# A change to a kernel

A Trainium2 kernel in Tile for eight cores. Each change is traced through the code before it is run; then its result is given, and at the end why.

## The inputs

From the reference program:

~~~python
kernel_name = 'mk_hybrid_d1_jaxref_r8_c76305'
~~~

The reference program's inputs, by name, type and shape, before any split over the cores:

~~~text
L0_attn_a_x: bfloat16 [4, 1024, 128]
L0_attn_a_Wq: bfloat16 [128, 128]
L0_attn_a_bq: bfloat16 [128]
L0_attn_a_Wk: bfloat16 [128, 128]
L0_attn_a_bk: bfloat16 [128]
L0_attn_a_Wv: bfloat16 [128, 128]
L0_attn_a_bv: bfloat16 [128]
L0_attn_a_Wo: bfloat16 [128, 128]
L0_attn_a_bo: bfloat16 [128]
L0_attn_a_layerscale: bfloat16 [128]
L0_attn_b_Wq: bfloat16 [128, 1024]
L0_attn_b_Wk: bfloat16 [128, 1024]
L0_attn_b_Wv: bfloat16 [128, 1024]
L0_attn_b_Wo: bfloat16 [1024, 128]
L0_ffn_ln_g: bfloat16 [128]
L0_ffn_ln_b: bfloat16 [128]
L0_ffn_router_w: bfloat16 [128, 8]
L0_ffn_eg: bfloat16 [8, 128]
L0_ffn_eb: bfloat16 [8, 128]
L0_ffn_W1: bfloat16 [8, 128, 512]
L0_ffn_b1: bfloat16 [8, 512]
L0_ffn_W2: bfloat16 [8, 128, 512]
L0_ffn_b2: bfloat16 [8, 512]
L0_ffn_Wo: bfloat16 [8, 512, 128]
L0_ffn_bo: bfloat16 [8, 128]
~~~

## The kernel

This version passes the check below. Parts that the changes do not touch are left out, as marked.

~~~python
import math
import concourse.bass as bass
import concourse.tile as tile
import concourse.dve_ops as dops
from concourse import mybir
from concourse.hw_specs import get_activation_tables
from concourse.replica_groups import get_hbm_peer
F32 = mybir.dt.float32
BF = mybir.dt.bfloat16
FP16 = mybir.dt.float16
ALU = mybir.AluOpType
ACT = mybir.ActivationFunctionType
AX = mybir.AxisListType
PSUM = bass.MemoryType.PSUM
EPS = 1e-5
LN_EXP_SET = list(get_activation_tables("TRN2")).index("natural_log_exp_and_others")
def input_shard_spec():
    return {"L0_attn_a_x": (("core_a", "core_b"), None, None)}
class K:
    pass
def rsqrt(nc, c, out, var, n):
    nc.vector.tensor_scalar(out, var, EPS, None, ALU.add)
    nc.gpsimd.tensor_tensor(out, out, c.nhalf[:, 0:n], ALU.pow)
def stats(nc, pool, src, n, tag):
    st = pool.tile([128, n, 6], F32, name=f"st_{tag}", tag=f"st_{tag}")
    mv = pool.tile([128, n, 2], F32, name=f"mv_{tag}", tag=f"mv_{tag}")
    for i in range(n):
        nc.vector.bn_stats(st[:, i, :], src(i))
    for i in range(n):
        nc.vector.bn_aggr(mv[:, i, :], st[:, i, :])
    return mv
def ln_stats(nc, c, pool, src, n, tag):
    mv = stats(nc, pool, src, n, tag)
    rs = pool.tile([128, n], F32, name=f"rs_{tag}", tag=f"rs_{tag}")
    rsqrt(nc, c, rs[:], mv[:, :, 1], n)
    return mv, rs
def eye(nc, t, n=128):
    nc.gpsimd.memset(t, 0.0)
    nc.gpsimd.affine_select(out=t, in_=t, compare_op=ALU.not_equal, fill=1.0,
                            base=0, pattern=[[-1, n]], channel_multiplier=1)
def consts(nc, c, pool):
    c.idh = pool.tile([128, 128], FP16, name="idh")
    eye(nc, c.idh[:])
    c.cen = pool.tile([128, 128], FP16, name="cen")
    nc.vector.tensor_scalar(c.cen[:], c.idh[:], 1.0 / 128, None, ALU.subtract)
    c.nhalf = pool.tile([128, 16], F32, name="nhalf")
    nc.vector.memset(c.nhalf[:], -0.5)
    c.one = pool.tile([128, 16], F32, name="one")
    nc.vector.memset(c.one[:], 1.0)
    c.onesb = pool.tile([128, 128], BF, name="onesb")
    nc.vector.memset(c.onesb[:], 1.0)
def consts2(nc, c, pool):
    c.idb = pool.tile([128, 128], BF, name="idb")
    nc.gpsimd.tensor_copy(c.idb[:], c.idh[:])
    c.id32 = pool.tile([128, 128], F32, name="id32")
    nc.gpsimd.tensor_copy(c.id32[:], c.idh[:])
    c.ind = pool.tile([128, 32], BF, name="ind")
    nc.gpsimd.memset(c.ind[:], 1.0)
    for k in range(2):
        nc.gpsimd.affine_select(out=c.ind[:, 16 * k:16 * k + 16], in_=c.ind[:, 16 * k:16 * k + 16], compare_op=ALU.is_ge, fill=0.0,
                                base=7, pattern=[[8, 16]], channel_multiplier=-1)
    c.m0 = pool.tile([128, 8, 16], F32, name="m0")
    nc.gpsimd.memset(c.m0[:], 1.0)
    nc.gpsimd.memset(c.m0[:, :, 0:1], 0.0)
    c.rr, c.d1 = [], []
    for k in range(2):
        c.rr.append(pool.tile([128, 8, 16], F32, name=f"rr{k}"))
        c.d1.append(pool.tile([128, 8, 16], F32, name=f"d1{k}"))
        nc.gpsimd.memset(c.rr[k][:], 0.0)
        nc.gpsimd.memset(c.d1[k][:], 0.0)
    c.sel = pool.tile([128, 8, 128], BF, name="sel")
    nc.gpsimd.tensor_copy(c.sel[:].rearrange("p g (j r) -> p (g j) r", r=8), c.idb[:, :, None].to_broadcast([128, 128, 8]))
def attn_a(tc, nc, c, ins, par, g):
    P = "L0_attn_a_"
    x = ins[P + "x"]
    with tc.tile_pool(name="aa", bufs=1) as p, tc.tile_pool(name="aaps", bufs=1, space=PSUM) as pp:
        xb = p.tile([128, 8, 128], BF, name="xb")
        W4 = p.tile([128, 4, 128], BF, name="W4")
        nc.sync.dma_start(out=xb[:, 0:4, :], in_=x[0, bass.ds(par * 512, 512), :].rearrange("(p i) d -> p i d", i=4))
        for j, n in enumerate(("Wq", "Wk", "Wv", "Wo")):
            nc.scalar.dma_start(out=W4[:, j, :], in_=ins[P + n][:, :])
        nc.sync.dma_start(out=xb[:, 4:8, :], in_=x[0, bass.ds((1 - par) * 512, 512), :].rearrange("(p i) d -> p i d", i=4))
        bcol = p.tile([128, 5], BF, name="bcol")
# ... lines 84 to 86 left out
        sg = p.tile([128, 1], F32, name="sg")
        nc.scalar.activation(sg[:], c.one[:, 0:1], ACT.Sqrt)
        epst = p.tile([128, 1], F32, name="epst")
        nc.vector.memset(epst[:], EPS)
        nlog = p.tile([128, 1], F32, name="nlog")
        nc.vector.memset(nlog[:], -math.log(1024.0))
        ws = p.tile([128, 3], F32, name="ws")
        nc.vector.tensor_reduce(ws[:], W4[:, 0:3, :], AX.X, ALU.add)
        cv = p.tile([128, 3], F32, name="cv")
        nc.vector.tensor_sub(cv[:], bcol[:, 0:3], ws[:])
        nc.vector.tensor_scalar(cv[:], cv[:], 1.0 / 128, None, ALU.mult)
        b32 = p.tile([128, 2], F32, name="b32")
        nc.vector.tensor_copy(b32[:], bcol[:, 3:5])
        Wc = p.tile([128, 4, 128], FP16, name="Wc")
# ... lines 101 to 103 left out
        wps = pp.tile([128, 4, 128], F32, name="wps", tag="t2")
        for j in range(4):
            nc.tensor.matmul(wps[:, j, :], Wc[:, j, :], c.cen[:] if j < 2 else c.idh[:], start=True, stop=True)
        WT = p.tile([128, 4, 128], FP16, name="WT")
        nc.scalar.copy(WT[:], wps[:])
        st = p.tile([128, 8, 6], F32, name="st")
        mv = p.tile([128, 8, 2], F32, name="mv")
        rs = p.tile([128, 8], F32, name="rs")
        xn = p.tile([128, 8, 128], FP16, name="xn")
        xnT = p.tile([128, 8, 128], FP16, name="xnT")
        for h in range(2):
# ... lines 115 to 123 left out
            tp = pp.tile([128, 4, 128], FP16, name="tp", tag=("t", "w2")[h])
# ... lines 125 to 129 left out
        dbo = p.tile([128, 128], FP16, name="dbo")
        nc.gpsimd.tensor_scalar(dbo[:], c.idh[:], b32[:, 0:1], b32[:, 1:2], ALU.mult, ALU.mult)
        qk = p.tile([128, 3, 512], FP16, name="qk")
        sq = p.tile([128, 3, 512], BF, name="sq")
        qps = pp.tile([128, 4, 128], F32, name="qps", tag="w", bufs=2)
        for i in range(4):
            nc.tensor.matmul(qps[:, i, :], xnT[:, i, :], WT[:, 0, :], start=True, stop=True)
        qt = p.tile([128, 4, 128], FP16, name="qt")
        nc.scalar.copy(qt[:], qps[:])
        qmv, qv = ln_stats(nc, c, p, lambda i: qps[:, i, :], 4, "q")
        qdg = p.tile([128, 4, 128], FP16, name="qdg")
        for i in range(4):
            nc.vector.tensor_scalar(qdg[:, i, :], c.idh[:], qv[:, i:i + 1], None, ALU.mult)
        v = p.tile([128, 8, 128], BF, name="v")
        kv = pp.tile([128, 8], F32, name="kv", tag="w3")
        rks = [p.tile([128, 4], F32, name=f"rk{h}") for h in range(2)]
        for h in range(2):
            kps = pp.tile([128, 512], F32, name="kps", tag="w", bufs=2)
# ... lines 148 to 155 left out
        qT = pp.tile([128, 4, 128], F32, name="qT", tag="w2")
# ... lines 157 to 159 left out
        for h in range(2):
            vp = pp.tile([128, 4, 128], F32, name="vp", tag="t2")
# ... lines 162 to 164 left out
        at = p.tile([128, 8, 512], BF, name="at")
        oT = pp.tile([128, 512], F32, name="oT", tag="w2")
        bps = pp.tile([128, 128], F32, name="bps", tag="w3")
        nc.tensor.matmul(bps[:], c.onesb[:], dbo[:], start=True, stop=True)
        nc.vector.tensor_tensor(c.x1[:], xb[:, 0:4, :], bps[:, None, :].to_broadcast([128, 4, 128]), ALU.add)
        for k in range(8):
            s = pp.tile([128, 512], F32, name="s", tag="w", bufs=2)
# ... lines 172 to 174 left out
        oTs = p.tile([128, 4, 128], BF, name="oTs")
        nc.vector.tensor_copy(oTs[:].rearrange("p a b -> p (a b)"), oT[:])
        pr = pp.tile([128, 4, 128], F32, name="pr", tag="t2")
# ... lines 178 to 180 left out
def ffn_dma(nc, c, ins, p, praw):
    P = "L0_ffn_"
    c.W1 = praw.tile([128, 8, 512], BF, name="W1")
    c.W2 = praw.tile([128, 8, 512], BF, name="W2")
    c.Wo = p.tile([128, 8, 4, 128], BF, name="Wo")
    c.e16 = p.tile([16, 128], BF, name="e16")
    nc.sync.dma_start(out=c.e16[0:8, :], in_=ins[P + "eg"][:, :])
    nc.sync.dma_start(out=c.e16[8:16, :], in_=ins[P + "eb"][:, :])
    c.b12 = p.tile([128, 2, 512], BF, name="b12")
# ... lines 190 to 192 left out
    for h in range(4):
        for t, n in ((c.W2, "W2"), (c.W1, "W1")):
            nc.sync.dma_start(out=t[:, 2 * h:2 * h + 2, :], in_=ins[P + n][2 * h:2 * h + 2].rearrange("e d h -> d e h"))
        if h == 0:
            c.rwb = p.tile([128, 8], BF, name="rwb")
            nc.sync.dma_start(out=c.rwb[:], in_=ins[P + "router_w"][:, :])
            c.gb = p.tile([1, 256], BF, name="gb")
            nc.sync.dma_start(out=c.gb[:, 0:128], in_=ins[P + "ln_g"][None, :])
            nc.sync.dma_start(out=c.gb[:, 128:256], in_=ins[P + "ln_b"][None, :])
    c.bo = p.tile([128, 128], BF, name="bo")
# ... lines 203 to 206 left out
def ffn_prep(nc, c, p, pp):
    c.rw = p.tile([128, 8], F32, name="rw")
    nc.gpsimd.tensor_copy(c.rw[:], c.rwb[:])
    c.lngb = p.tile([128, 2, 128], F32, name="lngb")
    gp = pp.tile([128, 256], F32, name="g", tag="h", bufs=6)
    nc.tensor.matmul(gp[:], c.onesb[0:1, :], c.gb[:], start=True, stop=True)
    nc.scalar.copy(c.lngb[:].rearrange("p a b -> p (a b)"), gp[:])
    t = pp.tile([128, 16], BF, name="tpe", tag="h", bufs=6)
    nc.tensor.transpose(t[:], c.e16[:], c.idb[0:16, 0:16])
    c.eT = p.tile([128, 16], F32, name="eT")
    nc.scalar.copy(c.eT[:], t[:])
    c.dT = p.tile([128, 8], F32, name="dT")
    nc.gpsimd.tensor_sub(c.dT[:], c.eT[:, 8:16], c.eT[:, 0:8])
    nc.gpsimd.tensor_scalar(c.dT[:], c.dT[:], 1.0 / 128, None, ALU.mult)
    c.b12s = p.tile([128, 2, 512], BF, name="b12s")
    nc.vector.tensor_scalar(c.b12s[:], c.b12[:], 1.0 / 128, None, ALU.mult)
    c.Wf = p.tile([128, 8, 2, 512], FP16, name="Wf")
def fold_weights(nc, c, p, pp):
    A = p.tile([128, 8, 128], FP16, name="A")
    for e in range(8):
        nc.gpsimd.tensor_scalar(A[:, e, :], c.idh[:], c.eT[:, e:e + 1], c.dT[:, e:e + 1], ALU.mult, ALU.add)
    for e in range(8):
        for j, W in ((1, c.W2), (0, c.W1)):
            w = pp.tile([128, 512], F32, name="wf", tag="h", bufs=6)
            nc.tensor.matmul(w[:], A[:, e, :], W[:, e, :], start=True, stop=False)
            nc.tensor.matmul(w[:], c.idb[:, e:e + 1].to_broadcast([128, 128]), c.b12s[:, j, :], start=False, stop=True)
            nc.scalar.copy(c.Wf[:, e, j, :], w[:])
def ffn(tc, nc, c, xin, xout, n, g):
    with tc.tile_pool(name=f"ff{n}", bufs=1) as p, tc.tile_pool(name=f"ffp{n}", bufs=1, space=PSUM) as pp:
        warm = p.tile([128, 1], F32, name="warm")
# ... lines 237 to 239 left out
        mv = stats(nc, p, lambda i: xin[:, i, :], 4, "f0")
        r2 = p.tile([128, 4], F32, name="r2")
        nc.vector.tensor_scalar(r2[:], mv[:, :, 1], 1.0 + EPS, EPS * EPS, ALU.mult, ALU.add)
        nc.gpsimd.tensor_tensor(r2[:], r2[:], c.nhalf[:, 0:4], ALU.pow)
        xf = p.tile([128, 4, 128], F32, name="xf")
# ... lines 245 to 249 left out
        xh = p.tile([128, 4, 128], FP16, name="xh")
        for i in range(4):
            nc.vector.tensor_scalar(xh[:, i, :], xf[:, i, :], mv3[:, i, 0:1], rs3[:, i:i + 1], ALU.subtract, ALU.mult)
        tp2 = pp.tile([128, 4, 128], FP16, name="tp2", tag="acc")
        for i in range(4):
            nc.tensor.transpose(tp2[:, i, :], xh[:, i, :], c.idh[:])
        xT = p.tile([128, 512], FP16, name="xT")
        nc.scalar.activation(xT[:].rearrange("p (a b) -> p a b", a=4), tp2[:], ACT.Identity, bias=c.one[:, 0:1])
        tp = pp.tile([128, 4, 128], F32, name="tp", tag="y")
        for i in range(4):
            nc.tensor.transpose(tp[:, i, :], xf[:, i, :], c.id32[:])
        xfT = p.tile([128, 4, 128], F32, name="xfT")
        nc.scalar.copy(xfT[:], tp[:])
        lgp = pp.tile([128, 4, 8], F32, name="lgp", tag="y")
        for i in range(4):
            nc.tensor.matmul(lgp[:, i, :], xfT[:, i, :], c.rw[:], start=True, stop=True)
        lg = p.tile([128, 4, 8], F32, name="lg")
        nc.vector.tensor_copy(lg[:], lgp[:])
        top = p.tile([128, 4, 8], F32, name="top")
        for i in range(4):
            nc.vector.max(top[:, i, :], lg[:, i, :])
        th = p.tile([128, 4], F32, name="th")
        g2 = p.tile([128, 4], F32, name="g2")
# ... lines 273 to 275 left out
        gate = p.tile([128, 4, 8], F32, name="gate")
        m1 = p.tile([128, 4, 8], F32, name="m1")
# ... lines 278 to 283 left out
        dg = p.tile([128, 8, 4, 128], FP16, name="dg")
# ... lines 285 to 292 left out
        acc = pp.tile([128, 4, 128], F32, name="acc", tag="acc")
        def second(e, hd):
            y = pp.tile([128, 4, 128], F32, name="y", tag="y")
            nc.tensor.matmul(y[:], c.idb[:, e:e + 1].to_broadcast([128, 128]), c.bo[:, None, :].to_broadcast([128, 4, 128]), start=True, stop=False, skip_group_check=True)
            for i in range(4):
                for k in range(4):
                    nc.tensor.matmul(y[:, i, :], hd[:, k, i * 128:(i + 1) * 128], c.Wo[:, e, k, :], start=False, stop=(k == 3), skip_group_check=True)
            yc = p.tile([128, 4, 128], FP16, name="yc", tag="yc", bufs=2)
            nc.vector.tensor_scalar(yc[:], y[:], 10000.0, -10000.0, ALU.min, ALU.max)
            return yc
        def gated(e, yc):
            for i in range(4):
                nc.tensor.matmul(acc[:, i, :], dg[:, e, i, :], yc[:, i, :], start=(e == 0 and i == 0), stop=(e == 7), skip_group_check=True)
        def layer1(st, j):
            e, kk = st // 2, st % 2
            ts = []
            for k in range(2):
                t = pp.tile([128, 512], F32, name=f"h{j}", tag="h", bufs=6)
                nc.tensor.matmul(t[:], c.Wf[:, e, j, :].rearrange("p (q k) -> p k q", k=4)[:, 2 * kk + k, :], xT[:], start=True, stop=True)
                ts.append(t)
            return ts
        def clipped(h2):
            cr = p.tile([128, 2, 512], FP16, name="cr", tag="cr", bufs=2)
            for k in range(2):
                nc.scalar.copy(cr[:, k, :], h2[k][:])
            cl = p.tile([128, 2, 512], FP16, name="cl", tag="cl", bufs=3)
            nc.vector.tensor_scalar(cl[:], cr[:], 20.0, -20.0, ALU.min, ALU.max)
            return cl
        cl = clipped(layer1(0, 1))
        hd, phd, yc = None, None, None
        for st in range(16):
            e, kk = st // 2, st % 2
            if kk == 0:
                phd, hd = hd, p.tile([128, 4, 512], FP16, name="hd", tag="hd", bufs=3)
            sl = p.tile([128, 2, 512], FP16, name="sl", tag="sl", bufs=3)
# ... lines 328 to 333 left out
            if phd is not None:
                if kk == 0:
                    yc = second(e - 1, phd)
                else:
                    gated(e - 1, yc)
        prev = hd
        gated(7, second(7, prev))
        if n == 0:
            nc.vector.tensor_add(xout[:], xin[:], acc[:])
        else:
            for h in range(2):
                nc.vector.tensor_add(xout[h][:].rearrange("p (a b) -> p a b", a=2), xin[:, 2 * h:2 * h + 2, :], acc[:, 2 * h:2 * h + 2, :])
def expert_loop(tc, nc, c, p, pp, xT, dg, xin, xout):
    nc.vector.tensor_copy(xout[:], xin[:])
    with tc.For_i(0, 8, 1) as e:
        one = bass.ds(e, 1)
        hd = p.tile([128, 4, 512], FP16, name="hdl", tag="hd")
        for k in range(4):
            hs = []
            for j in range(2):
                t = pp.tile([128, 512], F32, name=f"hl{j}", tag="h", bufs=6)
                w = c.Wf[:, one, j, :].rearrange("p o (q k) -> p k (o q)", k=4)[:, k, :]
                nc.tensor.matmul(t[:], w, xT[:], start=True, stop=True)
                hs.append(t)
            cl = p.tile([128, 512], FP16, name="cll", tag="cl", bufs=2)
            nc.vector.tensor_scalar(cl[:], hs[1][:], 20.0, -20.0, ALU.min, ALU.max)
            sl = p.tile([128, 512], FP16, name="sll", tag="sl", bufs=2)
            nc.scalar.activation(sl[:], cl[:], ACT.Silu)
            nc.vector.custom_op(dops.TENSOR_MUL_SAT, out=hd[:, k, :], in0=hs[0][:], in1=sl[:], s0=10000.0, s1=-10000.0)
        y = pp.tile([128, 4, 128], F32, name="yl", tag="y")
# ... lines 364 to 367 left out
        yc = p.tile([128, 4, 128], FP16, name="ycl", tag="yc")
        nc.vector.tensor_scalar(yc[:], y[:], 10000.0, -10000.0, ALU.min, ALU.max)
        acc = pp.tile([128, 4, 128], F32, name="accl", tag="acc")
        for i in range(4):
            nc.tensor.matmul(acc[:, i, :], dg[:, one, i, :].rearrange("p o d -> p (o d)"), yc[:, i, :], start=True, stop=True)
        nc.vector.tensor_add(xout[:], xout[:], acc[:])
def weights_of(nc, c, Mv, rL, rr, d1, tmp, part=None):
    if part != 1:
        nc.vector.tensor_copy(d1[:, :, 15], rL[:, :, 15])
        nc.vector.tensor_tensor(rr[:, :, 0:15], Mv[:, :, 0:15], rL[:, :, 0:15], ALU.mult)
    if part != 0:
        nc.vector.tensor_tensor_scan(tmp[:, ::-1], rr[:].rearrange("p a b -> p (a b)")[:, ::-1],
                                     d1[:].rearrange("p a b -> p (a b)")[:, ::-1], 0.0, ALU.mult, ALU.add)
def flash(tc, nc, c, p, KT, QT, V, oT, stat, xin, xout):
    ET = mybir.EngineType
    with tc.tile_pool(name="abw", bufs=1) as pw, tc.tile_pool(name="abp1", bufs=1, space=PSUM) as pp, \
            tc.manual_schedule(engines={ET.PE, ET.Activation, ET.DVE, ET.Pool}):
        st = {}
        def S(i, t):
            if i >= 8:
                return
            if t == 0:
                st[i] = K()
                st[i].E = pw.tile([128, 2, 8, 512], BF, name="E", tag="E", bufs=3)
            s = pp.tile([128, 2, 512], F32, name="s", tag="s", bufs=2)
            for h in range(2):
                nc.tensor.matmul(s[:, h, :], KT[64 * h:64 * h + 64, i, t * 128:(t + 1) * 128],
                                 QT[64 * h:64 * h + 64, i, :], start=True, stop=True)
            st[i].s = getattr(st[i], "s", {})
            st[i].s[t] = s
        def ex(i, t):
            nc.scalar.activation(st[i].E[:, :, t, :], st[i].s[t][:], ACT.Exp, scale=0.125)
        def Lsum(i, t):
            k = st[i]
            if t == 0:
                k.L = pp.tile([128, 256], F32, name="L", tag="L")
            for h in range(2):
                for q in range(2):
                    g = 32 * (2 * h + q)
                    nc.tensor.matmul(k.L[g:g + 32, :], c.ind[:], k.E[:, h, t, q * 256:(q + 1) * 256], start=(t == 0), stop=(t == 7))
        def mx(i, t):
            k = st[i]
            if t == 1:
                k.m = pw.tile([128, 2, 512], BF, name="m", tag="m", bufs=2)
                nc.vector.tensor_tensor(k.m[:], k.E[:, :, 0, :], k.E[:, :, 1, :], ALU.max)
            elif t > 1:
                nc.vector.tensor_tensor(k.m[:], k.m[:], k.E[:, :, t, :], ALU.max)
        def tpm(k):
            k.tp = pp.tile([128, 8, 128], BF, name="tpm", tag="x", bufs=2)
            for g in range(8):
                nc.tensor.transpose(k.tp[:, g, :], k.m[:, g // 4, (g % 4) * 128:(g % 4) * 128 + 128], c.idb[:])
        def recL(k, part):
            if part == 0:
                k.lL = pw.tile([128, 256], F32, name="lL", tag="lL", bufs=2)
                nc.scalar.activation(k.lL[:], k.L[:], ACT.Ln)
            elif part == 1:
                k.lp = pp.tile([128, 2, 4, 32], F32, name="lp", tag="x", bufs=2)
                for q in range(2):
                    nc.tensor.transpose(k.lp[:, q].rearrange("p a b -> p (a b)"), k.lL[:, q * 128:(q + 1) * 128], c.id32[:])
            else:
                k.rL = pw.tile([128, 8, 16], F32, name="rL", tag="rL", bufs=2)
                nc.scalar.activation(k.rL[:].rearrange("p (g q) j -> p q g j", q=2), k.lp[:, :, :, 0:16], ACT.Exp, scale=-1.0)
        def blkmax(k):
            k.bm = pw.tile([128, 128], F32, name="bm", tag="bm", bufs=2)
            nc.vector.tensor_reduce(k.bm[:], k.tp[:].rearrange("q g (j r) -> q (g j) r", r=8), AX.X, ALU.max)
        def runmax(i, k):
            k.M = pw.tile([128, 8, 16], F32, name="M", tag="M", bufs=2)
            nc.vector.tensor_tensor_scan(k.M[:].rearrange("p a b -> p (a b)"), c.m0[:].rearrange("p a b -> p (a b)"), k.bm[:], 0.0, ALU.mult, ALU.max)
            nc.gpsimd.tensor_copy(stat[:, i, :, 0], k.M[:, :, 0])
            nc.gpsimd.tensor_copy(stat[:, i, :, 1], k.M[:, :, 15])
        def wts(i, k, part):
            if part == 0:
                k.w = pw.tile([128, 128], BF, name="w", tag="w", bufs=2)
            weights_of(nc, c, k.M, k.rL, c.rr[i % 2], c.d1[i % 2], k.w, part)
        def wtr(k):
            k.wtp = pp.tile([128, 128], BF, name="wtp", tag="x", bufs=2)
            nc.tensor.transpose(k.wtp[:], k.w[:], c.idb[:])
        def wTc(k):
            k.wT = pw.tile([128, 128], BF, name="wT", tag="wT", bufs=2)
            nc.scalar.copy(k.wT[:], k.wtp[:])
        def expand(k, h):
            wp = pp.tile([128, 4, 128], F32, name="wp", tag="x", bufs=2)
            for q in range(4):
                nc.tensor.matmul(wp[:, q, :], c.sel[:, 4 * h + q, :], k.wT[:], start=True, stop=True)
            k.wp = getattr(k, "wp", {})
            k.wp[h] = wp
        def wcopy(k, h):
            if h == 0:
                k.wsb = pw.tile([128, 2, 512], BF, name="wsb", tag="wsb", bufs=2)
            nc.scalar.copy(k.wsb[:, h], k.wp[h][:].rearrange("p a b -> p (a b)"))
        def mul(k, t, eng):
            k.P = getattr(k, "P", {})
            d = eng is nc.vector
            k.P[t] = pw.tile([128, 2, 512], FP16, name="PD" if d else "PP", tag="PD" if d else "PP", bufs=6 if d else 5)
            eng.tensor_tensor(k.P[t][:], k.E[:, :, t], k.wsb[:], ALU.mult)
        def PV(i, t):
            k = st[i]
            n = getattr(k, "n", 0)
            if n == 0:
                k.o = pp.tile([128, 512], F32, name="ops", tag="o")
            for h in range(2):
                nc.tensor.matmul(k.o[64 * h:64 * h + 64, :], V[:, t, (2 * i + h) * 64:(2 * i + h + 1) * 64], k.P[t][:, h],
                                 start=(n == 0), stop=(n == 7))
            k.n = n + 1
        def proj(y, hps):
            for hp in hps:
                for q in range(4):
                    nc.tensor.matmul(y[:, q, :], oT[:, hp, q * 128:(q + 1) * 128], c.Wob[:, hp, :], start=(hp == 0 and q == 0), stop=(hp == 7), skip_group_check=True)
        def outT(i):
            nc.scalar.copy(oT[:, i, :], st[i].o[:])
        nD = {6: 6, 7: 6}
        mulD = {8: {0: [0], 1: [1], 2: [2], 3: [3], 4: [4], 5: [5]}, 9: {0: [0, 1, 2, 3, 4, 5]}}
# ... lines 480 to 484 left out
        pin = pw.tile([128, 1], F32, name="pin")
        nc.scalar.copy(pin[:], QT[:, 0, 0:1])
        nc.scalar.add_instruction(mybir.InstLoadActFuncSet(name=nc.get_next_instruction_name(), act_func_set_id=LN_EXP_SET, ins=[], outs=[]))
        S(0, 0)
        for i in range(10):
            for t in range(8):
                if t < 7:
                    S(i, t + 1)
                else:
                    S(i + 1, 0)
                if i < 8:
                    ex(i, t)
                a, b = st.get(i - 1), st.get(i - 2)
                muls = mulD.get(i, mulD0).get(t, ()) if b is not None else ()
                if i == 8 and t == 0:
                    Lsum(7, 7)
                    mx(7, 7)
                    tpm(a)
                if 3 <= i < 9:
                    for tt in late.get(t, ()):
                        PV(i - 3, tt)
                    if t == 3:
                        outT(i - 3)
                if i == 9 and t == 0:
                    outT(6)
                if i == 9 and t == 4:
                    yb = pp.tile([128, 2, 512], F32, name="yb", tag="s", bufs=2)[:, 0, :].rearrange("p (a b) -> p a b", a=4)
                    proj(yb, range(7))
                if a is not None and t == 6:
                    expand(a, 0)
                    expand(a, 1)
                if i < 8 and t >= 3:
                    for tt in lsum.get(t, ()):
                        Lsum(i, tt)
                    mx(i, t - 1)
                if a is not None:
                    if t == 0 and i < 8:
                        Lsum(i - 1, 7)
                        mx(i - 1, 7)
# ... lines 524 to 535 left out
                    if t == 3:
                        recL(a, 2)
                        wts(i - 1, a, 0)
                elif t == 2 and i < 8:
                    mx(i, 1)
                for tt in muls:
                    if not (i == 8 and t == 1):
                        mul(b, tt, nc.vector)
                if a is not None:
# ... lines 545 to 552 left out
                    if t == 7:
                        for tt in range(nD.get(i - 1, 4), 8):
                            mul(a, tt, nc.gpsimd)
                if b is not None:
                    for tt in pvs.get(i, pvs0).get(t, ()):
                        PV(i - 2, tt)
        outT(7)
        proj(yb, [7])
        nc.vector.tensor_add(xout[:], xin[:], yb)
def flash_shifted(tc, nc, c, p, KT, QT, V, oT):
    with tc.tile_pool(name="abw2", bufs=1) as pw, tc.tile_pool(name="abp3", bufs=1, space=PSUM) as pp:
        with tc.For_i(0, 8, 1) as i:
            Kc = pw.tile([128, 1024], FP16, name="Kc", tag="Kc")
            nc.vector.tensor_copy(Kc[:], KT[:, bass.ds(i, 1), :].rearrange("p o d -> p (o d)"))
            Qc = pw.tile([128, 512], FP16, name="Qc", tag="Qc")
            nc.vector.tensor_copy(Qc[:], QT[:, bass.ds(i, 1), :].rearrange("p o d -> p (o d)"))
            Vc = pw.tile([128, 8, 128], FP16, name="Vc", tag="Vc")
            nc.vector.tensor_copy(Vc[:], V[:, :, bass.ds(i * 128, 128)])
            def scores(t, last):
                s = pp.tile([128, 2, 512], F32, name="s2", tag="s")
                for h in range(2):
                    nc.tensor.matmul(s[:, h, :], Kc[64 * h:64 * h + 64, t * 128:(t + 1) * 128],
                                     Qc[64 * h:64 * h + 64, :], start=True, stop=last, skip_group_check=True)
                return s
            mx = pw.tile([128, 2, 512], F32, name="mx2", tag="mx")
            for t in range(8):
                s = scores(t, True)
                if t == 0:
                    nc.vector.tensor_copy(mx[:], s[:])
                else:
                    nc.vector.tensor_tensor(mx[:], mx[:], s[:], ALU.max)
            mq = pw.tile([128, 8], F32, name="mq", tag="mq")
            for g in range(8):
                tp = pp.tile([128, 128], F32, name="tpf", tag="x")
                nc.tensor.transpose(tp[:], mx[:, g // 4, (g % 4) * 128:(g % 4) * 128 + 128], c.id32[:])
                nc.vector.tensor_reduce(mq[:, g:g + 1], tp[:], AX.X, ALU.max)
            mb = pw.tile([128, 8], BF, name="mb", tag="mb")
            nc.vector.tensor_scalar(mb[:], mq[:], -1.0, None, ALU.mult)
            mt = pp.tile([8, 128], BF, name="mt", tag="x")
            nc.tensor.transpose(mt[:], mb[:], c.idb[:])
            mT = pw.tile([8, 128], BF, name="mT", tag="mT")
            nc.vector.tensor_copy(mT[:], mt[:])
            E = pw.tile([128, 2, 8, 512], BF, name="E2", tag="E")
            for t in range(8):
                s = scores(t, False)
                for g in range(8):
                    nc.tensor.matmul(s[:, g // 4, (g % 4) * 128:(g % 4) * 128 + 128], c.idb[0:8, g:g + 1].to_broadcast([8, 128]), mT[:],
                                     start=False, stop=True, skip_group_check=True)
                nc.scalar.activation(E[:, :, t, :], s[:], ACT.Exp, scale=0.125)
            L = pp.tile([128, 8, 16], F32, name="L2", tag="L")
            for h in range(2):
# ... lines 604 to 606 left out
            m = pw.tile([128, 2, 512], BF, name="m2", tag="m")
            nc.vector.tensor_tensor(m[:], E[:, :, 0, :], E[:, :, 1, :], ALU.max)
            for t in range(2, 8):
                nc.vector.tensor_tensor(m[:], m[:], E[:, :, t, :], ALU.max)
            tp = pp.tile([128, 8, 128], BF, name="tpm2", tag="x")
            for g in range(8):
                nc.tensor.transpose(tp[:, g, :], m[:, g // 4, (g % 4) * 128:(g % 4) * 128 + 128], c.idb[:])
            bm = pw.tile([128, 128], F32, name="bm2", tag="bm")
            nc.vector.tensor_reduce(bm[:], tp[:].rearrange("q g (j r) -> q (g j) r", r=8), AX.X, ALU.max)
            M = pw.tile([128, 8, 16], F32, name="M2", tag="M")
            nc.vector.tensor_tensor_scan(M[:].rearrange("p a b -> p (a b)"), c.m0[:].rearrange("p a b -> p (a b)"), bm[:], 0.0, ALU.mult, ALU.max)
            rL = pw.tile([128, 8, 16], F32, name="rL2", tag="rL")
            nc.vector.tensor_scalar(rL[:], L[:], 1e-30, None, ALU.max)
            nc.vector.reciprocal(rL[:], rL[:])
            w = pw.tile([128, 128], BF, name="w2", tag="w")
            weights_of(nc, c, M, rL, c.rr[0], c.d1[0], w)
            wtp = pp.tile([128, 128], BF, name="wtp2", tag="x")
            nc.tensor.transpose(wtp[:], w[:], c.idb[:])
            wT = pw.tile([128, 128], BF, name="wT2", tag="wT")
            nc.vector.tensor_copy(wT[:], wtp[:])
            o = pp.tile([128, 512], F32, name="o2", tag="o")
            Pm = pw.tile([128, 2, 8, 512], FP16, name="Pm2", tag="Pm")
            for h in range(2):
                wp = pp.tile([128, 4, 128], F32, name="wp2", tag="x")
                for q in range(4):
                    nc.tensor.matmul(wp[:, q, :], c.sel[:, 4 * h + q, :], wT[:], start=True, stop=True)
                wsb = pw.tile([128, 512], BF, name="wsb2", tag="wsb")
                nc.vector.tensor_copy(wsb[:], wp[:].rearrange("p a b -> p (a b)"))
                nc.vector.tensor_tensor(Pm[:, h], E[:, h], wsb[:, None, :].to_broadcast([128, 8, 512]), ALU.mult)
                for t in range(8):
                    nc.tensor.matmul(o[64 * h:64 * h + 64, :], Vc[:, t, h * 64:(h + 1) * 64], Pm[:, h, t, :], start=(t == 0), stop=(t == 7))
            nc.vector.tensor_copy(oT[:, bass.ds(i, 1), :].rearrange("p o d -> p (o d)"), o[:])
def attn_b(tc, nc, c, ins, p, xin, xout):
    P = "L0_attn_b_"
    if True:
        Wq = c.Wqkv[:, 0]
        Wk = c.Wqkv[:, 1]
        Wv = c.Wqkv[:, 2]
        KT = p.tile([128, 8, 1024], FP16, name="KT")
        QT = p.tile([128, 8, 512], FP16, name="QT")
        V = p.tile([128, 8, 1024], FP16, name="V")
        with tc.tile_pool(name="ab0", bufs=1) as p0, tc.tile_pool(name="abp0", bufs=1, space=PSUM) as pp:
            gath = p0.tile([128, 2, 512], FP16, name="gath")
            passed = p.tile([1, 1], FP16, name="passed")
            mv, rs = ln_stats(nc, c, p, lambda i: xin[:, i, :], 4, "b0")
            xh = p0.tile([128, 4, 128], FP16, name="xhb")
            for i in range(4):
                nc.vector.tensor_scalar(xh[:, i, :], xin[:, i, :], mv[:, i, 0:1], rs[:, i:i + 1], ALU.subtract, ALU.mult)
            tp = pp.tile([128, 4, 128], FP16, name="tpx", tag="t")
            for i in range(4):
                nc.tensor.transpose(tp[:, i, :], xh[:, i, :], c.idh[:])
            qx = p0.tile([128, 512], FP16, name="qx")
            nc.scalar.copy(qx[:].rearrange("p (a b) -> p a b", a=4), tp[:])
            for i in range(4):
                nc.vector.tensor_copy(gath[:, bass.ds(c.par, 1), :].rearrange("d o (i m j r) -> d (o i) j m r", i=4, m=2, j=8)[:, i],
                                      tp[:, i, :].rearrange("d (j m r) -> d j m r", j=8, m=2))
            with tc.collective(replica_groups=[list(range(8))], shared_outs=[gath[:]], sems=2) as cc:
                recv, pas = cc.sems
                inc = cc.remote_sem_update_broadcast(pas).ins.remote_sem_inc()
                for arm in tc.SwitchCoreId([mybir.EngineType.Pool], n=128):
                    half = arm.logical % 2
                    peer = get_hbm_peer(arm.pa)
                    cc.remote_dma(gath[:, half, :], gath[:, half, :], remote_sem=recv, pid=peer.peer_pid,
                                  routing_id=peer.peer_routing_id, dma_engine_mask=peer.peer_dma_mask)
                cc.wait_inc(recv, 16, acquire=[gath[:]])
                cc.wait_inc(pas, inc, acquire=[passed[:]])
            xg = gath[:].rearrange("d b (t s) -> d t b s", t=8)
            xp = p0.tile([128, 8, 2, 64], FP16, name="xp")
            nc.vector.tensor_copy(xp[:], xg)
            ev = [0]
            def evac(out, in_):
                ev[0] += 1
                (nc.scalar.copy if ev[0] % 2 else nc.vector.tensor_copy)(out, in_)
            for h2 in range(4):
                ps = pp.tile([128, 2, 512], F32, name="qp", tag="qp", bufs=3)
                for k in range(2):
                    hp = 2 * h2 + k
                    nc.tensor.matmul(ps[:, k, :], Wq[:, hp * 128:(hp + 1) * 128], qx[:], start=True, stop=True)
                evac(QT[:, 2 * h2:2 * h2 + 2, :], ps[:])
            for hp in range(8):
                ps = pp.tile([128, 2, 512], F32, name="kp", tag="qp", bufs=3)
                for hb in range(2):
                    nc.tensor.matmul(ps[:, hb, :], Wk[:, hp * 128:(hp + 1) * 128], xg[:, 4 * hb:4 * hb + 4], start=True, stop=True)
                evac(KT[:, hp, :].rearrange("p (a b) -> p a b", a=2), ps[:])
            for t in range(8):
                ps = pp.tile([128, 2, 512], F32, name="vp", tag="qp", bufs=3)
                for hb in range(2):
                    nc.tensor.matmul(ps[:, hb, :], xp[:, t].rearrange("d b s -> d (b s)"), Wv[:, hb * 512:(hb + 1) * 512], start=True, stop=True)
                evac(V[:, t, :].rearrange("p (a b) -> p a b", a=2), ps[:])
        oT = p.tile([128, 8, 512], FP16, name="oT")
        stat = p.tile([128, 8, 8, 2], F32, name="stat")
        flag = p.tile([1, 1], mybir.dt.int32, name="flag")
        flash(tc, nc, c, p, KT, QT, V, oT, stat, xin, xout)
        with tc.tile_pool(name="abf", bufs=1, space=PSUM) as pp:
            ok = p.tile([128, 2], F32, name="ok")
            nc.vector.tensor_reduce(ok[:, 0:1], stat[:, :, :, 0].rearrange("p a b -> p (a b)"), AX.X, ALU.min)
            nc.vector.tensor_reduce(ok[:, 1:2], stat[:, :, :, 1].rearrange("p a b -> p (a b)"), AX.X, ALU.max)
            okb = p.tile([128, 2], BF, name="okb")
            nc.vector.tensor_scalar(okb[:, 0:1], ok[:, 0:1], 1e-20, None, ALU.is_ge)
            nc.vector.tensor_scalar(okb[:, 1:2], ok[:, 1:2], 1e20, None, ALU.is_le)
            fp = pp.tile([1, 2], F32, name="fp")
            nc.tensor.matmul(fp[:], c.onesb[:, 0:1], okb[:], start=True, stop=True)
            fs = p.tile([1, 1], F32, name="fs")
            nc.vector.tensor_reduce(fs[:], fp[:], AX.X, ALU.min)
            nc.vector.tensor_scalar(flag[:], fs[:], 127.5, None, ALU.is_lt)
    def redo():
        flash_shifted(tc, nc, c, p, KT, QT, V, oT)
        out_proj(tc, nc, c, oT, xin, xout)
    return flag, redo
def out_proj(tc, nc, c, oT, xin, xout):
    with tc.tile_pool(name="abp2", bufs=1, space=PSUM) as pp:
        y = pp.tile([128, 4, 128], F32, name="yb")
        for i in range(4):
            for hp in range(8):
                nc.tensor.matmul(y[:, i, :], oT[:, hp, i * 128:(i + 1) * 128], c.Wob[:, hp, :], start=(hp == 0), stop=(hp == 7))
        nc.vector.tensor_add(xout[:], xin[:], y[:])
def kernel(tc, ins, outs):
    nc = tc.nc
    c = K()
    out = outs[0]
    pid = nc.partition_id()
    par = pid % 2
    c.par = par
    with tc.tile_pool(name="glob", bufs=1) as g:
        consts(nc, c, g)
        c.x1 = g.tile([128, 4, 128], F32, name="x1")
        c.x2 = g.tile([128, 4, 128], F32, name="x2")
        c.Wqkv = g.tile([128, 3, 1024], BF, name="Wqkv")
        c.Wob = g.tile([128, 8, 128], BF, name="Wob")
        with tc.tile_pool(name="raw", bufs=1) as praw:
            def load_rest():
                ffn_dma(nc, c, ins, g, praw)
                for j, n in enumerate(("Wq", "Wk", "Wv")):
                    nc.sync.dma_start(out=c.Wqkv[:, j, :], in_=ins["L0_attn_b_" + n][:, :])
                nc.sync.dma_start(out=c.Wob[:], in_=ins["L0_attn_b_Wo"][:, :].rearrange("(a p) d -> p a d", p=128))
            c.load_rest = load_rest
            attn_a(tc, nc, c, ins, par, g)
            ffn(tc, nc, c, c.x1, c.x2, 0, g)
        c.x3 = g.tile([128, 4, 128], F32, name="x3")
        mine = [g.tile([128, 256], BF, name=f"mine{h}") for h in range(2)]
        every = [g.tile([128, 8, 256], BF, name=f"every{h}") for h in range(2)]
        with tc.tile_pool(name="ab", bufs=1) as p:
            flag, redo = attn_b(tc, nc, c, ins, p, c.x2, c.x1)
            ffn(tc, nc, c, c.x1, mine, 1, g)
            fv = nc.values_load(flag[0:1, 0:1], min_val=0, max_val=1)
            with tc.If(fv > 0):
                redo()
                ffn(tc, nc, c, c.x1, c.x3, 2, g)
                for h in range(2):
                    nc.vector.tensor_copy(mine[h][:].rearrange("p (a b) -> p a b", a=2), c.x3[:, 2 * h:2 * h + 2, :])
        with tc.collective(replica_groups=[list(range(8))], shared_outs=[t[:] for t in every], sems=2) as cc:
            for h in range(2):
                inc = cc.remote_dma_broadcast_einops(every[h][:], mine[h][:], remote_sem=cc.sems[h], repeat="R p f -> S p R f")
                cc.wait_inc(cc.sems[h], inc, acquire=[every[h][:]])
        ov = out[:, :, :].rearrange("b s d -> (b s) d").rearrange("(r p h i) d -> h p r (i d)", r=8, p=128, h=2)
        for h in range(2):
            (nc.sync, nc.scalar)[h].dma_start(out=ov[h], in_=every[h][:])
~~~

## The check

Each version is built for the chip and then run in the instruction-level simulator with its race detector on. The run must end, and the outputs must be finite and agree with the reference within bounds. A version can fail by a data race, a semaphore race, a deadlock, NaN or inf, wrong values, a read of memory that it has not written, or a refusal by the build. The simulator fills memory that was never written with NaN and refuses most reads of bytes that still belong to an earlier tile. Tile gives a tile its slot at its first write; tiles of one tag take their slots in the order in which the code first writes them, while other ready work may be reordered; a deadlock over slots is found when the kernel is built.

## Change 1, to the kernel above

~~~diff
--- before.py
+++ after.py
@@ -1,3 +1,4 @@
+import contextlib
 import math
 import concourse.bass as bass
 import concourse.tile as tile
@@ -378,7 +379,9 @@
     if part != 0:
         nc.vector.tensor_tensor_scan(tmp[:, ::-1], rr[:].rearrange("p a b -> p (a b)")[:, ::-1],
                                      d1[:].rearrange("p a b -> p (a b)")[:, ::-1], 0.0, ALU.mult, ALU.add)
-def flash(tc, nc, c, p, KT, QT, V, oT, stat, xin, xout):
+def i16(ap):
+    return ap.bitcast(mybir.dt.int16)
+def flash(tc, nc, c, p, KT, QT, V, oT, stat, xin, xout, defer):
     ET = mybir.EngineType
     with tc.tile_pool(name="abw", bufs=1) as pw, tc.tile_pool(name="abp1", bufs=1, space=PSUM) as pp, \
             tc.manual_schedule(engines={ET.PE, ET.Activation, ET.DVE, ET.Pool}):
@@ -410,8 +413,16 @@
             if t == 1:
                 k.m = pw.tile([128, 2, 512], BF, name="m", tag="m", bufs=2)
                 nc.vector.tensor_tensor(k.m[:], k.E[:, :, 0, :], k.E[:, :, 1, :], ALU.max)
+            elif i < 2 and t in (2, 3, 4):
+                if t == 3:
+                    k.m2 = pw.tile([128, 2, 512], BF, name="m2", tag="m2")
+                    nc.gpsimd.tensor_tensor(i16(k.m2[:]), i16(k.E[:, :, 2, :]), i16(k.E[:, :, 3, :]), ALU.max)
+                elif t == 4:
+                    nc.gpsimd.tensor_tensor(i16(k.m2[:]), i16(k.m2[:]), i16(k.E[:, :, t, :]), ALU.max)
             elif t > 1:
                 nc.vector.tensor_tensor(k.m[:], k.m[:], k.E[:, :, t, :], ALU.max)
+                if i < 2 and t == 7:
+                    nc.vector.tensor_tensor(k.m[:], k.m[:], k.m2[:], ALU.max)
         def tpm(k):
             k.tp = pp.tile([128, 8, 128], BF, name="tpm", tag="x", bufs=2)
             for g in range(8):
@@ -482,9 +493,16 @@
         pvs0 = {4: [4], 5: [0], 6: [1, 5], 7: [2]}
         late = {0: [3], 1: [6], 2: [7]}
         lsum = {3: [0, 1, 2], 4: [3], 5: [4], 6: [5], 7: [6]}
-        pin = pw.tile([128, 1], F32, name="pin")
-        nc.scalar.copy(pin[:], QT[:, 0, 0:1])
-        nc.scalar.add_instruction(mybir.InstLoadActFuncSet(name=nc.get_next_instruction_name(), act_func_set_id=LN_EXP_SET, ins=[], outs=[]))
+        nd = {0: [2, 1, 1, 1, 1, 1, 2, 1], 1: [1] * 8}
+        left = list(defer)
+        cnt = [0]
+        def deferred():
+            f, dst = left.pop(0)
+            tag = "o" if cnt[0] >= 10 or cnt[0] % 3 == 2 else "x"
+            cnt[0] += 1
+            ps = pp.tile([128, 512], F32, name="dps", tag=tag, bufs=2 if tag == "x" else 1)
+            f(ps[:])
+            return lambda: nc.vector.tensor_copy(dst, ps[:])
         S(0, 0)
         for i in range(10):
             for t in range(8):
@@ -492,8 +510,11 @@
                     S(i, t + 1)
                 else:
                     S(i + 1, 0)
+                ev = [deferred() for _ in range(nd[i][t])] if i < 2 else []
                 if i < 8:
                     ex(i, t)
+                for f in ev:
+                    f()
                 a, b = st.get(i - 1), st.get(i - 2)
                 muls = mulD.get(i, mulD0).get(t, ()) if b is not None else ()
                 if i == 8 and t == 0:
@@ -636,7 +657,13 @@
                 for t in range(8):
                     nc.tensor.matmul(o[64 * h:64 * h + 64, :], Vc[:, t, h * 64:(h + 1) * 64], Pm[:, h, t, :], start=(t == 0), stop=(t == 7))
             nc.vector.tensor_copy(oT[:, bass.ds(i, 1), :].rearrange("p o d -> p (o d)"), o[:])
-def attn_b(tc, nc, c, ins, p, xin, xout):
+def rsqrt_act(nc, c, out, var):
+    nc.scalar.activation(out, var, ACT.Ln, bias=c.epst[:])
+    nc.scalar.activation(out, out, ACT.Exp, scale=-0.5)
+def exp_table(nc, pin, src):
+    nc.scalar.copy(pin, src)
+    nc.scalar.add_instruction(mybir.InstLoadActFuncSet(name=nc.get_next_instruction_name(), act_func_set_id=LN_EXP_SET, ins=[], outs=[]))
+def attn_b(tc, nc, c, ins, p, cc, xin, xout):
     P = "L0_attn_b_"
     if True:
         Wq = c.Wqkv[:, 0]
@@ -645,34 +672,38 @@
         KT = p.tile([128, 8, 1024], FP16, name="KT")
         QT = p.tile([128, 8, 512], FP16, name="QT")
         V = p.tile([128, 8, 1024], FP16, name="V")
-        with tc.tile_pool(name="ab0", bufs=1) as p0, tc.tile_pool(name="abp0", bufs=1, space=PSUM) as pp:
-            gath = p0.tile([128, 2, 512], FP16, name="gath")
-            passed = p.tile([1, 1], FP16, name="passed")
-            mv, rs = ln_stats(nc, c, p, lambda i: xin[:, i, :], 4, "b0")
+        xp = p.tile([128, 8, 2, 64], FP16, name="xp")
+        gath = c.gath
+        with tc.tile_pool(name="ab0", bufs=1) as p0, tc.tile_pool(name="abp0", bufs=1, space=PSUM) as pp, \
+                tc.manual_schedule(engines={mybir.EngineType.Activation}):
+            xT = p0.tile([128, 512], FP16, name="xTb")
+            passed = p0.tile([1, 1], FP16, name="passed")
+            pin = p0.tile([128, 4], F32, name="pin")
+            exp_table(nc, pin[:, 0:1], xin[:, 0, 0:1])
+            mv = stats(nc, p0, lambda i: xin[:, i, :], 4, "b0")
+            rs = p0.tile([128, 4], F32, name="rsb")
+            rsqrt_act(nc, c, rs[:], mv[:, :, 1])
             xh = p0.tile([128, 4, 128], FP16, name="xhb")
             for i in range(4):
                 nc.vector.tensor_scalar(xh[:, i, :], xin[:, i, :], mv[:, i, 0:1], rs[:, i:i + 1], ALU.subtract, ALU.mult)
-            tp = pp.tile([128, 4, 128], FP16, name="tpx", tag="t")
+            tps = []
             for i in range(4):
-                nc.tensor.transpose(tp[:, i, :], xh[:, i, :], c.idh[:])
+                tp = pp.tile([128, 128], FP16, name="tpx", tag="t", bufs=2)
+                nc.tensor.transpose(tp[:], xh[:, i, :], c.idh[:])
+                nc.vector.tensor_copy(xT[:].rearrange("d (i m j r) -> d i j m r", i=4, m=2, j=8)[:, i],
+                                      tp[:].rearrange("d (j m r) -> d j m r", j=8, m=2))
+            recv, pas = cc.sems
+            for arm in tc.SwitchCoreId([mybir.EngineType.Pool], n=128):
+                half = arm.logical % 2
+                peer = get_hbm_peer(arm.pa)
+                cc.remote_dma(gath[:, half, :], xT[:], remote_sem=recv, pid=peer.peer_pid,
+                              routing_id=peer.peer_routing_id, dma_engine_mask=peer.peer_dma_mask)
+            cc.wait_inc(recv, 16, acquire=[gath[:]])
+            cc.wait_inc(pas, c.pas_inc, acquire=[passed[:]])
             qx = p0.tile([128, 512], FP16, name="qx")
-            nc.scalar.copy(qx[:].rearrange("p (a b) -> p a b", a=4), tp[:])
             for i in range(4):
-                nc.vector.tensor_copy(gath[:, bass.ds(c.par, 1), :].rearrange("d o (i m j r) -> d (o i) j m r", i=4, m=2, j=8)[:, i],
-                                      tp[:, i, :].rearrange("d (j m r) -> d j m r", j=8, m=2))
-            with tc.collective(replica_groups=[list(range(8))], shared_outs=[gath[:]], sems=2) as cc:
-                recv, pas = cc.sems
-                inc = cc.remote_sem_update_broadcast(pas).ins.remote_sem_inc()
-                for arm in tc.SwitchCoreId([mybir.EngineType.Pool], n=128):
-                    half = arm.logical % 2
-                    peer = get_hbm_peer(arm.pa)
-                    cc.remote_dma(gath[:, half, :], gath[:, half, :], remote_sem=recv, pid=peer.peer_pid,
-                                  routing_id=peer.peer_routing_id, dma_engine_mask=peer.peer_dma_mask)
-                cc.wait_inc(recv, 16, acquire=[gath[:]])
-                cc.wait_inc(pas, inc, acquire=[passed[:]])
-            xg = gath[:].rearrange("d b (t s) -> d t b s", t=8)
-            xp = p0.tile([128, 8, 2, 64], FP16, name="xp")
-            nc.vector.tensor_copy(xp[:], xg)
+                nc.vector.tensor_copy(qx[:].rearrange("d (i j m r) -> d i j m r", i=4, m=2, j=8)[:, i],
+                                      xT[:].rearrange("d (i m j r) -> d i j m r", i=4, m=2, j=8)[:, i])
             ev = [0]
             def evac(out, in_):
                 ev[0] += 1
@@ -683,20 +714,36 @@
                     hp = 2 * h2 + k
                     nc.tensor.matmul(ps[:, k, :], Wq[:, hp * 128:(hp + 1) * 128], qx[:], start=True, stop=True)
                 evac(QT[:, 2 * h2:2 * h2 + 2, :], ps[:])
-            for hp in range(8):
+            nc.vector.tensor_copy(gath[:, bass.ds(c.par, 1), :].rearrange("p o f -> p (o f)"), xT[:])
+            xg = gath[:].rearrange("d b (t s) -> d t b s", t=8)
+            def projK(ps, hp, hb):
+                nc.tensor.matmul(ps, Wk[:, hp * 128:(hp + 1) * 128], xg[:, 4 * hb:4 * hb + 4], start=True, stop=True)
+            def projV(ps, t, hb):
+                nc.tensor.matmul(ps, xp[:, t].rearrange("d b s -> d (b s)"), Wv[:, hb * 512:(hb + 1) * 512], start=True, stop=True)
+            nK, nV = 3, 4
+            for hp in range(nK):
                 ps = pp.tile([128, 2, 512], F32, name="kp", tag="qp", bufs=3)
                 for hb in range(2):
-                    nc.tensor.matmul(ps[:, hb, :], Wk[:, hp * 128:(hp + 1) * 128], xg[:, 4 * hb:4 * hb + 4], start=True, stop=True)
+                    projK(ps[:, hb, :], hp, hb)
                 evac(KT[:, hp, :].rearrange("p (a b) -> p a b", a=2), ps[:])
-            for t in range(8):
+                if hp == 0:
+                    nc.vector.tensor_copy(xp[:], xg)
+            for t in range(nV):
                 ps = pp.tile([128, 2, 512], F32, name="vp", tag="qp", bufs=3)
                 for hb in range(2):
-                    nc.tensor.matmul(ps[:, hb, :], xp[:, t].rearrange("d b s -> d (b s)"), Wv[:, hb * 512:(hb + 1) * 512], start=True, stop=True)
+                    projV(ps[:, hb, :], t, hb)
                 evac(V[:, t, :].rearrange("p (a b) -> p a b", a=2), ps[:])
+        defer = []
+        for t in range(nV, 8):
+            for hb in range(2):
+                defer.append((lambda ps, t=t, hb=hb: projV(ps, t, hb), V[:, t, hb * 512:(hb + 1) * 512]))
+        for hp in range(nK, 8):
+            for hb in range(2):
+                defer.append((lambda ps, hp=hp, hb=hb: projK(ps, hp, hb), KT[:, hp, hb * 512:(hb + 1) * 512]))
         oT = p.tile([128, 8, 512], FP16, name="oT")
         stat = p.tile([128, 8, 8, 2], F32, name="stat")
         flag = p.tile([1, 1], mybir.dt.int32, name="flag")
-        flash(tc, nc, c, p, KT, QT, V, oT, stat, xin, xout)
+        flash(tc, nc, c, p, KT, QT, V, oT, stat, xin, xout, defer)
         with tc.tile_pool(name="abf", bufs=1, space=PSUM) as pp:
             ok = p.tile([128, 2], F32, name="ok")
             nc.vector.tensor_reduce(ok[:, 0:1], stat[:, :, :, 0].rearrange("p a b -> p (a b)"), AX.X, ALU.min)
@@ -729,6 +776,9 @@
     c.par = par
     with tc.tile_pool(name="glob", bufs=1) as g:
         consts(nc, c, g)
+        c.gath = g.tile([128, 2, 512], FP16, name="gath")
+        c.epst = g.tile([128, 1], F32, name="epst")
+        nc.vector.memset(c.epst[:], EPS)
         c.x1 = g.tile([128, 4, 128], F32, name="x1")
         c.x2 = g.tile([128, 4, 128], F32, name="x2")
         c.Wqkv = g.tile([128, 3, 1024], BF, name="Wqkv")
@@ -741,12 +791,16 @@
                 nc.sync.dma_start(out=c.Wob[:], in_=ins["L0_attn_b_Wo"][:, :].rearrange("(a p) d -> p a d", p=128))
             c.load_rest = load_rest
             attn_a(tc, nc, c, ins, par, g)
+            es = contextlib.ExitStack()
+            cc = es.enter_context(tc.collective(replica_groups=[list(range(8))], shared_outs=[c.gath[:]], sems=2))
+            c.pas_inc = cc.remote_sem_update_broadcast(cc.sems[1]).ins.remote_sem_inc()
             ffn(tc, nc, c, c.x1, c.x2, 0, g)
         c.x3 = g.tile([128, 4, 128], F32, name="x3")
         mine = [g.tile([128, 256], BF, name=f"mine{h}") for h in range(2)]
         every = [g.tile([128, 8, 256], BF, name=f"every{h}") for h in range(2)]
         with tc.tile_pool(name="ab", bufs=1) as p:
-            flag, redo = attn_b(tc, nc, c, ins, p, c.x2, c.x1)
+            flag, redo = attn_b(tc, nc, c, ins, p, cc, c.x2, c.x1)
+            es.close()
             ffn(tc, nc, c, c.x1, mine, 1, g)
             fv = nc.values_load(flag[0:1, 0:1], min_val=0, max_val=1)
             with tc.If(fv > 0):
~~~

### Trace

1. Hunks in order.
   - `contextlib` import; `i16` bitcasts an AP to int16; `flash` gains `defer`.
   - `mx`: for i < 2, t = 2, 3, 4 move to GpSimd in a new tile `m2` (tag "m2", one slot), merged at t = 7.
   - `flash`: `pin`, its copy and the table load go; `nd`, `left`, `cnt` and `deferred` come. The new PSUM tile `dps` sits on tags "x" and "o".
   - `attn_b`: `rsqrt_act` and `exp_table` are new. `xp` moves to `p`, and `gath` becomes `c.gath` in `glob`. ACT is manually scheduled, and `tp` is one bank per i (tag "t", 2 slots). `xT` is the remote source, and `qx` is made from `xT`. K for hp 3..7 and V for t 4..7 are deferred.
   - `kernel`: `c.gath` and `c.epst` are added. The collective opens after `attn_a`, broadcasts `sems[1]` there, and closes after `attn_b`.

2. Does `mx` still cover eight blocks? For i = 0: t = 1 gives max(E0, E1) in `k.m`; t = 2 does nothing; t = 3 writes `m2` = max(E2, E3); t = 4 adds E4; t = 5, 6, 7 fold E5..E7 into `k.m`; t = 7 then folds `k.m2`. All eight enter. E holds exponentials, so the bf16 values are non-negative and their int16 patterns order the same way. All int16 values are below 2^24, so an fp32 path keeps them exact. GpSimd touches SBUF only.

3. Can `m2`'s single slot block? The first tile is last read by `mx(0, 7)` at i = 1, t = 0. The second is first written by `mx(1, 3)` at i = 1, t = 4. The reader stands earlier in every queue's code order. GpSimd's second step reads on each partition what the same core wrote, so the core-to-core hazard the Trainium skill states for GpSimd is not met.

4. Does `deferred` run dry or leave work? `defer` has 4·2 + 5·2 = 18 entries. `nd[0]` sums to 2+1+1+1+1+1+2+1 = 10 and `nd[1]` to 8, so 18 are popped.

5. Are the results ready? Entries 0..7 are V and are popped by i = 0, t = 6. Entries 8 and 9 are K for hp 3, popped at i = 0, t = 6 and t = 7. The last, hp 7, comes at i = 1, t = 7. `S(3, 0)` first reads KT[:, 3] at i = 2, t = 7, and `PV(0, 4)` is at i = 2, t = 4. S(2, ·) uses hp 2, made beforehand since `nK` = 3. Writers precede readers in code order, and tile dependencies cover the semaphores.

6. Slots of "x" and "o". At i = 0 the tags by cnt are x, x, o, x, x, o, x, x, o, x. At t = 0 two matmuls are emitted before either copy, onto two x slots. At t = 6, cnt 7 takes x (the previous copies are already in the code) and cnt 8 takes o, whose holder cnt 5 was copied at t = 4. For i = 1, cnt 10..17 all use o, each copied within its t. No printed line at i = 0 uses x otherwise, since `a` is None. The next o user is `k.o` at i = 2, t = 4, after cnt 17's copy. Every slot wait points to an earlier instruction, so no cycle forms.

7. PSUM in banks. Flash: s 2·2, L 1, x 2, o 1 = 8; `dps` is 2048 bytes, one bank. `abp0`: "t" 2 + "qp" 3·2 = 8. Both fit exactly.

8. SBUF during flash. `abw`: E 49152, PD 12288, PP 10240, m 4096, wsb 4096, m2 2048, the rest about 6 KiB: 88064 bytes. `ab`: KT 16384, V 16384, QT 8192, oT 8192, xp 2048, small tiles: about 51.7 kB. `glob`, from printed tiles: about 63 kB. The sum of about 203 kB against about 208 KiB leaves roughly 10 kB, and the unseen tiles of `ffn` cannot be counted.

9. Layouts. `xT` takes `tp` from (j, m, r) into memory order (i, m, j, r), just as `gath` did. `qx` reads view (i, j, m, r) of that and writes memory order (i, j, m, r), restoring the token order. `gath` half `par` gets `xT` flat, the same bytes as before.

10. Who writes `gath` before `xg` reads it? The peer writes half `arm.logical % 2`, its own parity, into this core's `gath`. `cc.wait_inc(recv, 16, acquire=[gath[:]])` precedes the copy of `xT` into `bass.ds(c.par, 1)`, and both precede `projK` and the `xp` copy. All 1024 columns are written, and the local write follows the acquire.

11. The remote send now reads `xT`, which lives in `p0` and is freed before `es.close()`. Could `abw` overwrite it in flight? The old source `gath` was also in `p0`, but its collective closed first. The send is an accessor of `xT`, and a tile's release depends on all its accessors, so reuse of the bytes waits on it. That the wait means local read completion for a remote DMA is not printed. A residual doubt stays.

12. Early broadcast of `pas`. Its increment had no data input before either, and `wait_inc(pas, c.pas_inc, acquire=[passed[:]])` still stands before the collective closes. The second collective opens after `es.close()`, so its semaphores are not taken while these are live. Each core's send depends on its own `xT` and the group's readiness, not on receiving, so no cross-core cycle appears.

13. Nesting: the collective spans the end of `praw`, two PSUM pools, both manual schedules and `SwitchCoreId`. `gath` belongs to `glob`, which outlives all. Whether the builder objects to this non-nested exit is not shown by any line.

14. ACT tables. `exp_table` copies from `xin`, which is `x2`, written by the last add of `ffn`, after its activations. Then the load, Ln and Exp follow in ACT's fixed order. The Trainium skill says `natural_log_exp_and_others` holds both exp and ln, and that copy is in every set. Up to the last exponential of flash, the printed ACT work is copies, Ln and Exp. Lines 237 to 239 of `ffn` are left out and are not judged.

15. Numerics. exp(−0.5·ln(var + EPS)) replaces the power. `c.epst` is memset in `glob` before use; var + EPS is positive. The Trainium skill gives exp an error of up to about 187 ULP, far below fp16 rounding of `xh`.

16. Weighing: no certain fault was found. The riskiest new access is the remote read of `xT` in a pool freed before the collective closes; the release's dependence on all accessors closes it. Next is the long-open collective, which no printed line refuses. A pass is the forecast.

Verdict before the run: it passes the check (chance of passing: 74 in 100).

### Result

The version passed the check.

## Why change 1 passed

A near version was refused by the build:

~~~text
AssertionError: tensor_tensor on nc.gpsimd: max with in0 dt.bfloat16, in1 dt.bfloat16 and out dt.bfloat16 has no Pool-engine datapath: with a floating-point out the Pool engine runs only pow, or add, subtract and mult on floating-point inputs (neuron-cc: NCC_IBIR766 "the Pool engine only supports pow/add/subtract/mult for float TensorTensor", or NCC_IXCG966 / NCC_IXCG083 when in0 is a 32- or 64-bit integer); use nc.vector.tensor_tensor
~~~

From that version to this one:

~~~diff
--- before.py
+++ after.py
@@ -380,4 +380,6 @@
         nc.vector.tensor_tensor_scan(tmp[:, ::-1], rr[:].rearrange("p a b -> p (a b)")[:, ::-1],
                                      d1[:].rearrange("p a b -> p (a b)")[:, ::-1], 0.0, ALU.mult, ALU.add)
+def i16(ap):
+    return ap.bitcast(mybir.dt.int16)
 def flash(tc, nc, c, p, KT, QT, V, oT, stat, xin, xout, defer):
     ET = mybir.EngineType
@@ -415,7 +417,7 @@
                 if t == 3:
                     k.m2 = pw.tile([128, 2, 512], BF, name="m2", tag="m2")
-                    nc.gpsimd.tensor_tensor(k.m2[:], k.E[:, :, 2, :], k.E[:, :, 3, :], ALU.max)
+                    nc.gpsimd.tensor_tensor(i16(k.m2[:]), i16(k.E[:, :, 2, :]), i16(k.E[:, :, 3, :]), ALU.max)
                 elif t == 4:
-                    nc.gpsimd.tensor_tensor(k.m2[:], k.m2[:], k.E[:, :, t, :], ALU.max)
+                    nc.gpsimd.tensor_tensor(i16(k.m2[:]), i16(k.m2[:]), i16(k.E[:, :, t, :]), ALU.max)
             elif t > 1:
                 nc.vector.tensor_tensor(k.m[:], k.m[:], k.E[:, :, t, :], ALU.max)
~~~

The easiest place to break was the new GpSimd maximum in `mx`. The near version ran `nc.gpsimd.tensor_tensor(k.m2[:], k.E[:, :, 2, :], k.E[:, :, 3, :], ALU.max)` on bfloat16, and the build refused it. The message gives the rule: with a floating-point out, the Pool engine runs only pow, or add, subtract and mult on floating-point inputs. The two differing calls wrap every operand in `i16`, that is `ap.bitcast(mybir.dt.int16)`, so the out is int16, not floating-point, and the builder accepts the max for it.

The values stay right because E comes from `ACT.Exp` and is non-negative, and non-negative bfloat16 patterns order alike as int16. They are below 2^15, hence exact in fp32. The merge `nc.vector.tensor_tensor(k.m[:], k.m[:], k.m2[:], ALU.max)` reads the bits as bfloat16 again.

The other risk was the exchange. `cc.wait_inc(recv, 16, acquire=[gath[:]])` executes nothing by default; it makes this core's later reads and writes of `gath` wait for the count. The local copy into `bass.ds(c.par, 1)`, `projK` and the `xp` copy all come later in the code, so they are held. The deferred work is also complete: 8 V and 10 K entries against 10 + 8 pops.

On a chip. No chip run of this version is shown, and a pass in the simulator leaves that open.

The trace in hindsight. The forecast was right. Step 2 bears on the deciding place, but only in part: it checks that int16 keeps the order and that GpSimd stays in SBUF. It does not ask whether the Pool engine has a max for the dtype, the very rule the near version's message states. Steps 4, 5, 6 and 10 close the deferral and the exchange.

Step 12's "before the collective closes" places no engine wait: `wait_inc` only declares the count, and later accesses of `passed` and the kernel's end are among what waits for it.

The pass settles for the checker the doubts of step 11 (release of `xT`), step 13 (the non-nested exit) and step 8 (space). Steps 8 and 14 met left-out `ffn` lines and said so. One count is false: the two PSUM pools of step 13 are four in the printed code, `ffp0`, `abp0`, `abp1` and `abf`, all opened and closed while the collective is open. Its doubt stays the same.

To carry over. When an elementwise operation moves to GpSimd, check that the Pool engine has that operation for the out dtype; where an integer view is used for a bfloat16 max, check also that the values are non-negative.
